# A change to a kernel

A Trainium2 kernel in raw Bass. Each change is traced through the code before it is run; then its result is given, and at the end why.

## The inputs

From the reference program:

~~~python
kernel_name = 'mk_gnn_preln_d4_gnn_r8_35d8ca'
~~~

The reference program's inputs, by name, type and shape:

~~~text
x: float32 [12500, 64]
src: int32 [212500]
dst: int32 [212500]
edge_attr_32: float32 [212500, 32]
L0_gnn_Wh: float32 [4, 64, 64]
L0_gnn_weight: float32 [256, 64]
L1_gnn_W: float32 [64, 128]
L1_gnn_b: float32 [64]
L2_gnn_W1: float32 [64, 128]
L2_gnn_as1: float32 [8, 16]
L2_gnn_ad1: float32 [8, 16]
L2_gnn_b1: float32 [128]
L2_gnn_W2: float32 [128, 128]
L2_gnn_as2: float32 [8, 16]
L2_gnn_ad2: float32 [8, 16]
L2_gnn_b2: float32 [128]
L2_gnn_W3: float32 [128, 64]
L2_gnn_as3: float32 [1, 64]
L2_gnn_ad3: float32 [1, 64]
L2_gnn_b3: float32 [64]
L2_gnn_Wp: float32 [64, 64]
L2_gnn_bp: float32 [64]
L3_gnn_u: float32 [64]
L3_gnn_W1a: float32 [96, 128]
L3_gnn_b1a: float32 [128]
L3_gnn_W1b: float32 [128, 128]
L3_gnn_b1b: float32 [128]
L3_gnn_W1c: float32 [128, 64]
L3_gnn_b1c: float32 [64]
L3_gnn_W2a: float32 [129, 128]
L3_gnn_b2a: float32 [128]
L3_gnn_W2b: float32 [128, 64]
L3_gnn_b2b: float32 [64]
~~~

## The kernel

This version passes the check below. Parts that the changes do not touch are left out, as marked.

~~~python
from contextlib import ExitStack
import numpy as np
import concourse.bass as bass
from concourse import mybir
F32 = mybir.dt.float32
BF16 = mybir.dt.bfloat16
I32 = mybir.dt.int32
ALU = mybir.AluOpType
ACT = mybir.ActivationFunctionType
AX = mybir.AxisListType
P = 128
N = 12500
E = 212500
D = 64
DE = 32
NT = -(-N // P)
NP = NT * P
GT = 16
# ... lines 19 to 21 left out
T = NG * GT
# ... lines 23 to 25 left out
H0 = 4
# ... lines 27 to 31 left out
QUADS = GT // QT
BANK = 512
CHUNK = NT // 7
CHUNKS = [slice(t, t + CHUNK) for t in range(0, NT, CHUNK)]
G4 = range(4)
B2 = range(2)
# ... lines 38 to 40 left out
    def __init__(self, ph, name, per_turn=0, inc=1, ahead=0):
        self.sem, self.per_turn, self.inc, self.ahead = ph.sem(name), per_turn, inc, ahead
# ... lines 43 to 56 left out
    def sb(self, name, shape, dt=F32):
        return self.stack.enter_context(self.nc.sbuf_tensor(f"{self.name}_{name}", shape, dt))
    def ps(self, name, shape, dt=F32):
        return self.stack.enter_context(self.nc.psum_tensor(f"{self.name}_{name}", shape, dt))
    def sem(self, name):
        s = self.nc.alloc_semaphore(f"{self.name}_{name}")
        self.sems.append(s)
        return s
# ... lines 65 to 90 left out
def over(ap, n):
    return ap.unsqueeze(len(ap.shape)).to_broadcast([*ap.shape, n])
# ... lines 93 to 119 left out
class Kernel:
    def __init__(self, nc, ins, out):
        self.nc, self.ins, self.out = nc, ins, out
        self.top = ExitStack()
    def sb(self, name, shape, dt=F32):
        return self.top.enter_context(self.nc.sbuf_tensor(name, shape, dt))
    def dram(self, name, shape, dt=F32):
        return self.nc.dram_tensor(name, shape, dt, kind="Internal").ap()
    def constants(self):
        self.x = self.sb("x", [P, NT, D])
        self.feat = self.sb("feat", [P, NT, 2 * D])
# ... lines 131 to 144 left out
        self.attr_d = self.dram("attr_d", (EP, DE))
# ... lines 146 to 148 left out
        self.attr_copied = self.nc.alloc_semaphore("attr_copied")
        ph = Phase(self.nc, "const")
# ... lines 151 to 166 left out
        def vector(e):
            e.wait_ge(numbered, 2)
            e.tensor_copy(self.iota_free[:, :], iota_i[:, :])
            e.tensor_copy(self.iota_part[:, :], part_i[:, :])
        ph.run(gpsimd=gpsimd, vector=vector)
    def destinations(self, ph, known):
# ... lines 173 to 179 left out
        ps, off_ps = both[:, 0:P], both[:, P:P + 1]
# ... lines 181 to 184 left out
        summed = Tally(ph, "d_summed", 2 * QUADS, ahead=2)
        set_up, opened, scanned, offsets, ve = (ph.sem(k) for k in ("d_set_up", "d_opened", "d_scanned", "d_offsets", "d_ve"))
# ... lines 187 to 235 left out
    def first_pass(self, table, out, last):
        ph = Phase(self.nc, "e0")
# ... lines 238 to 253 left out
        summed = Tally(ph, "summed", U, ahead=U)
# ... lines 255 to 270 left out
        halved = Tally(ph, "halved", U, ahead=2 * QUADS)
# ... lines 272 to 293 left out
        ve, scanned, offsets, tables_made, tables_out, tables_in = (
            ph.sem(k) for k in ("ve", "scanned", "offsets", "tables_made", "tables_out", "tables_in"))
# ... lines 296 to 503 left out
        ph.run(sync=sync, gpsimd=gpsimd, vector=vector, scalar=scalar, tensor=tensor)
    def sort(self):
        ph = Phase(self.nc, "sort0")
        raw = [ph.sb(f"raw{k}", [P, 2, GT], I32) for k in B2]
        pair = [ph.sb(f"pair{k}", [P, GT, 2], I32) for k in B2]
        attr = [ph.sb(f"attr{k}", [P, GT, DE]) for k in B2]
# ... lines 510 to 543 left out
        first, table0, ready, turns = (ph.sem(k) for k in ("first", "table0", "ready", "turns"))
# ... lines 545 to 556 left out
                    e.dma_start(attr[k][:, :, :], self.ins["attr"][g, :, :, :].rearrange("g p t f -> (g p) t f")).then_inc(loaded[k].sem, 16)
        def vector(e):
# ... lines 559 to 563 left out
            def values(it, s):
# ... lines 565 to 568 left out
                e.tensor_tensor_reduce(out=junk[s % 2][:, 1, :], in0=ps_look[s % 2][:, 0:P], in1=hot[s % 2][:, 1, :],
                                       scale=1.0, scalar=0.0, op0=ALU.mult, op1=ALU.add,
# ... lines 571 to 683 left out
        ph.run(sync=sync, vector=vector, tensor=tensor, scalar=scalar, gpsimd=gpsimd, when=self.unsorted)
    def sort_rows(self):
        ph = Phase(self.nc, "sort1")
# ... lines 687 to 728 left out
        first, table0, ready, turns = (ph.sem(k) for k in ("first", "table0", "ready", "turns"))
# ... lines 730 to 738 left out
        def vector(e):
# ... lines 740 to 764 left out
            def values(it, s):
# ... lines 766 to 769 left out
                e.tensor_tensor_reduce(out=junk[s % 2][:, 1, :], in0=ps_look[s % 2][:, 0:P], in1=hot[s % 2][:, 1, :],
                                       scale=1.0, scalar=0.0, op0=ALU.mult, op1=ALU.add,
# ... lines 772 to 891 left out
        ph.run(sync=sync, vector=vector, tensor=tensor, scalar=scalar, gpsimd=gpsimd)
    def carried_pass(self, values, out, last):
        ph = Phase(self.nc, "e1")
# ... lines 895 to 912 left out
        summed = Tally(ph, "summed", U, ahead=U)
# ... lines 914 to 998 left out
        def vector(e):
            e.sem_inc(equaled.sem, equaled.ahead)
            e.sem_inc(added.sem, added.ahead)
            staged(e, dve_step)
        def scalar(e):
            for k in B2:
                e.dma_start(ph.prime(), self.ident[0:16, 0:1]).then_inc(stored[k].sem, 16)
            e.sem_inc(copied.sem, copied.ahead)
            staged(e, act_step)
            for k in B2:
                e.wait_ge(stored[k].sem, stored[k].at(0, NG // 2))
        ph.run(sync=sync, tensor=tensor, vector=vector, scalar=scalar)
    def boundaries(self, s, rows=None, values=None):
        ph = Phase(self.nc, f"bound{s}")
# ... lines 1013 to 1028 left out
        keys_in, keys_out, keys_spread, keys_kept, spans_in, numbered, ve = (
            ph.sem(k) for k in ("keys_in", "keys_out", "keys_spread", "keys_kept", "spans_in", "numbered", "ve"))
# ... lines 1031 to 1085 left out
        ph.run(sync=sync, gpsimd=gpsimd, vector=vector)
    def edge_pass(self, name, kind, table, out, last, values=None, heads=1, ch=D, weights=None):
        ph = Phase(self.nc, name)
        U = len(G4) * QUADS
        gat, attr = kind == "gat", kind == "attr"
# ... lines 1091 to 1112 left out
        summed = Tally(ph, "summed", U, ahead=U)
# ... lines 1114 to 1118 left out
        if attr:
# ... lines 1120 to 1124 left out
            h_t = [ph.sb(f"h_t{k}", [P, QT, P]) for k in B2]
# ... lines 1126 to 1134 left out
        if gat:
# ... lines 1136 to 1140 left out
            score = ph.sb("score", [P, GT, heads])
# ... lines 1142 to 1149 left out
            halved = Tally(ph, "halved", n4)
# ... lines 1151 to 1155 left out
            scores = Tally(ph, "scores", 4 * n4)
            score_up = Tally(ph, "score_up", n4)
            topped = Tally(ph, "topped", n4)
            top_up = Tally(ph, "top_up", n4)
            less = Tally(ph, "less", n4)
            exped = Tally(ph, "exped", n4)
# ... lines 1162 to 1354 left out
        def act_stage(e, it, new, mid, old):
# ... lines 1356 to 1358 left out
            if mid is not None:
                sm = small[mid % 2]
                e.wait_ge(less.sem, less.at(it, mid + 1))
                e.activation(got[buf(mid)][:, :, HF:FG], diff[:, :, :], ACT.Exp).then_inc(exped.sem, 1)
# ... lines 1363 to 1367 left out
            if new is not None:
# ... lines 1369 to 1373 left out
                e.activation(equal_b[new % 2][:, :, :], equal[new % NE][:, :, :], ACT.Copy).then_inc(halved.sem, 1)
# ... lines 1375 to 1383 left out
        def tensor(e):
            e.sem_inc(summed.sem, summed.ahead)
# ... lines 1386 to 1427 left out
        def scalar(e):
# ... lines 1429 to 1437 left out
            else:
                with e.Fori(0, TURNS) as it:
                    for q in range(U + 3):
# ... lines 1441 to 1444 left out
                        if 1 <= q < U + 1:
                            e.wait_ge(first.sem, first.at(it, q))
                            e.wait_ge(second.sem, second.at(it, q - 2))
                            e.activation(h_t[(q - 1) % 2][:, :, :], ps_first[:, :, :], ACT.Relu).then_inc(relued.sem, 1)
# ... lines 1449 to 1452 left out
        ph.run(sync=sync, gpsimd=gpsimd, tensor=tensor, vector=vector, scalar=scalar)
    def finish_sums(self, name, s, out, last, FO, heads=0):
        HF = FO - 2 * heads
        ph = Phase(self.nc, name)
# ... lines 1457 to 1460 left out
        ps = [ph.ps(f"ps{k}", [P, QT, P]) for k in range(8)]
        link = self.links[:, s, :]
        loaded, patch_in, turned, kept, ve, scanned, patched, patch_out = (
            ph.sem(k) for k in ("loaded", "patch_in", "turned", "kept", "ve", "scanned", "patched", "patch_out"))
        quads = [(b0, min(QT, TB - b0)) for b0 in range(0, TB, QT)]
        NQ = len(quads)
        if heads:
            H = slice(0, heads)
            ch = HF // heads
            m_t, s_t, scale, decay, neg = (ph.sb(k, [heads, T]) for k in ("m_t", "s_t", "scale", "decay", "neg"))
# ... lines 1471 to 1474 left out
            picked, maxed, less, exped, weighed, summed, m_up, m_in, s_up, s_in, wide, used = (ph.sem(k) for k in (
# ... lines 1476 to 1501 left out
        def tensor(e):
# ... lines 1503 to 1512 left out
            if heads:
# ... lines 1514 to 1518 left out
                e.wait_ge(weighed, 1)
# ... lines 1520 to 1526 left out
                e.wait_ge(summed, 1)
# ... lines 1528 to 1536 left out
        def scalar(e):
            n = 0
            for to, cols, f in ins:
                for b0, m in quads:
                    n += 1
                    e.wait_ge(turned, n)
                    e.activation(to[0:f, b0 * P:(b0 + m) * P], ps[(n - 1) % NQ][0:f, 0:m, :].rearrange("p a b -> p (a b)"), ACT.Copy).then_inc(kept, 1)
            if heads:
                e.wait_ge(less, 2)
                e.activation(scale[:, :], scale[:, :], ACT.Exp).then_inc(exped, 1)
                e.activation(decay[:, :], decay[:, :], ACT.Exp).then_inc(exped, 1)
                e.wait_ge(m_up, 1)
                e.activation(rows[:, :, HF + heads:FO], small[0], ACT.Copy).then_inc(m_in, 1)
                merge.scalar(e)
                e.wait_ge(s_up, 1)
                e.activation(rows[:, :, HF:HF + heads], small[1], ACT.Copy).then_inc(s_in, 1)
            for b0, m in quads:
                n += 1
                e.wait_ge(turned, n)
                e.activation(rows[:, b0:b0 + m, 0:F], ps[b0 // QT][:, 0:m, 0:F], ACT.Copy).then_inc(kept, 1)
        def vector(e):
# ... lines 1558 to 1578 left out
            e.tensor_tensor(scale[:, :], m_t[:, :], m_run[:, 1:T + 1], ALU.subtract).then_inc(less, 1)
            e.tensor_tensor(decay[:, :], m_run[:, 0:T], m_run[:, 1:T + 1], ALU.subtract).then_inc(ve, 1)
            e.wait_ge(ve, c(1))
            e.tensor_scalar(decay[:, :], decay[:, :], 0.0, None, ALU.min).then_inc(less, 1)
            e.wait_ge(exped, 2)
            e.wait_ge(kept, 2 * NQ)
            e.tensor_tensor(decay[:, :], decay[:, :], link[H, :], ALU.mult).then_inc(weighed, 1)
            e.tensor_tensor(s_t[:, :], s_t[:, :], scale[:, :], ALU.mult).then_inc(ve, 1)
            e.wait_ge(ve, c(1))
            e.wait_ge(weighed, 1)
            e.tensor_tensor_scan(s_run[:, 1:T + 1], decay[:, :], s_t[:, :], 0.0, ALU.mult, ALU.add).then_inc(summed, 1)
# ... lines 1590 to 1596 left out
            e.wait_ge(patch_in, 16)
            def rows_in():
                e.wait_ge(s_in, 1)
                e.wait_ge(kept, ups + NQ)
            merge.vector(e, patch[:, :, :], rows[:, :, 0:HF], rows[:, :, HF:HF + heads], rows[:, :, HF + heads:FO], rows_in)
            e.sem_inc(patched, 1)
        ph.run(sync=sync, gpsimd=gpsimd, tensor=tensor, vector=vector, scalar=scalar)
    def block0(self):
        ins = self.ins
        table0 = self.dram("table0", (NP, D))
        h = self.feat[:, :, 0:D]
        score = self.feat[:, :, D:D + H0]
        n_chunks = len(CHUNKS)
        turned_h = Phase(self.nc, "b0t")
        h_t = turned_h.sb("h_t", [D, NT, P])
# ... lines 1612 to 1625 stand in the diff
                if j == 0:
                    e.dma_start(wh[:, :, :], ins["L0_gnn_Wh"].rearrange("h d e -> d h e")).then_inc(wh_in, 16)
            for i in B2:
                e.dma_start(line[i][:, :], ins["dst_line"][i:i + EP].rearrange("(p t) -> p t", t=T)).then_inc(line_in, 16)
        def gpsimd(e):
            e.dma_start(self.pairs_d.rearrange("(g p t) c -> g p (t c)", p=P, t=GT),
                        ins["pairs"].rearrange("g p t c -> g p (t c)")).then_inc(pairs_copied, 16)
# ... lines 1633 to 1650 stand in the diff
                e.tensor_copy(line_f[i][:, :], line[i][:, :]).then_inc(ve, 1)
            e.wait_ge(ve, 2)
            e.tensor_tensor(falls[:, :], line_f[0][:, :], line_f[1][:, :], ALU.is_gt).then_inc(ve, 1)
# ... lines 1654 to 1686 stand in the diff
                            pattern=[[-1, NT], [0, H0]], channel_multiplier=-NT).then_inc(real, 1)
            e.wait_ge(topped, 1)
# ... lines 1689 to 1694 stand in the diff
            e.tensor_reduce(top[:, :], att[:, :, :].rearrange("p t h -> p h t"), AX.X, ALU.max).then_inc(topped, 1)
            e.wait_ge(top_done, 1)
            e.tensor_tensor(att[:, :, :], att[:, :, :], across(top_all[:, :], NT), ALU.subtract).then_inc(less, 1)
            e.wait_ge(exped, 1)
            e.reduce_sum(total[:, :], att[:, :, :].rearrange("p t h -> p h t"), axis=AX.X).then_inc(totaled, 1)
            e.wait_ge(total_done, 1)
            e.reciprocal(total_all[:, :], total_all[:, :]).then_inc(ve, 1)
# ... lines 1702 to 1720 stand in the diff
        def tensor(e):
            e.wait_ge(wo_in, 16)
            for b in range(PAIRS):
                if b >= 4:
                    e.wait_ge(read, b - 3)
                for i in B2:
                    last_i = e.matmul(ps_o[b % 4][:, i, :], h_t[:, 2 * b + i, :], wo[:, :, :].rearrange("d h e -> d (h e)"),
                                      start=True, stop=True)
                last_i.then_inc(made, 1)
        def sync(e):
            e.dma_start(wo[:, :, :], ins["L0_gnn_weight"].rearrange("(h d) e -> d h e", h=H0)).then_inc(wo_in, 16)
            for j, ts in enumerate(CHUNKS):
                e.wait_ge(summed, ts.stop // 2)
                e.dma_start(nodes(table0)[:, ts, :], y[:, ts, :]).then_inc(y_out, 16)
            e.wait_ge(y_out, n_chunks * 16)
        ph.run(sync=sync, gpsimd=gpsimd, tensor=tensor, vector=vector, scalar=scalar)
# ... lines 1737 to 1744 left out
    def close0_open1(self, out):
        ins = self.ins
        self.table_p, table_q = self.dram("table_p", (NP, D)), self.dram("table_q", (NP, 3 * D), BF16)
        ph = Phase(self.nc, "b0c")
        agg, ex = ph.sb("agg", [P, NT, D]), ph.sb("ex", [P, CHUNK, D])
        w = ph.sb("w", [D, 2, D])
        bias = ph.sb("bias", [P, D])
        own = ph.sb("own", [P, NT, D])
        other = ph.sb("other", [P, NT, 3, D], BF16)
# ... lines 1754 to 1756 left out
        norm = LayerNormChunk(self, ph)
        w_in, tables_out, added = ph.sem("w_in"), ph.sem("tables_out"), ph.sem("added")
        lin = ChunkLinear(self, ph, "lin", self.feat[:, :, 0:D], w[:, :, :].rearrange("i a o -> i (a o)"), 2 * D, 6, norm.ready)
# ... lines 1760 to 1764 left out
        def sync(e):
# ... lines 1766 to 1768 left out
            for j, ts in enumerate(CHUNKS):
                lin.done(e, j)
# ... lines 1771 to 1774 left out
        def gpsimd(e):
            collect.gpsimd(e)
            spread_q.gpsimd(e, lin.done)
            e.wait_ge(tables_q_out, len(CHUNKS) * 16)
            tiles_q.gpsimd(e)
            spread.gpsimd(e, lin.done)
# ... lines 1781 to 1797 left out
        def vector(e):
            collect.vector(e)
            e.wait_ge(w_in, 48)
            def join(j):
                ts = CHUNKS[j]
                collect.ready(e, ts)
                elu.vector(e, agg[:, ts, :], ex[:, :, :])
                e.tensor_tensor(self.x[:, ts, :], self.x[:, ts, :], agg[:, ts, :], ALU.add).then_inc(added, 1)
                e.wait_ge(added, j + 1)
            for j in range(len(CHUNKS) + 1):
                if j < len(CHUNKS):
                    join(j)
                if j:
                    lin.vector(e, j - 1, split)
                if j < len(CHUNKS):
                    norm.vector(e, j)
        def scalar(e):
            for j in range(len(CHUNKS) + 1):
                if j < len(CHUNKS):
                    elu.scalar(e, ex[:, :, :])
                if j:
                    lin.scalar(e, j - 1)
                if j < len(CHUNKS):
                    norm.scalar(e, j)
        ph.run(sync=sync, gpsimd=gpsimd, tensor=tensor, vector=vector, scalar=scalar)
    def block1(self):
        self.sort_rows()
        self.boundaries(1, self.table_p, self.values1)
        ins = self.ins
# ... lines 1827 to 1830 left out
        n_chunks = len(CHUNKS)
        ph = Phase(self.nc, "b1c")
# ... lines 1833 to 1837 left out
        norm = LayerNormChunk(self, ph)
# ... lines 1839 to 1857 left out
        def vector(e):
            opened.clear(e)
            collect.vector(e)
            e.wait_ge(own_in, 16)
            for j in range(n_chunks + 1):
                if j < n_chunks:
                    lin2.vector(e, j, join)
                if j:
                    opened.vector(e, j - 1)
                if j < n_chunks:
                    norm.vector(e, j)
        def scalar(e):
            for j in range(n_chunks + 1):
                if j < n_chunks:
                    lin2.scalar(e, j)
                if j:
                    opened.lin.scalar(e, j - 1)
                if j < n_chunks:
                    norm.scalar(e, j)
        ph.run(sync=sync, gpsimd=gpsimd, tensor=tensor, vector=vector, scalar=scalar)
# ... lines 1878 to 1885 left out
    def gat_next(self, n, heads, ch, tables, out, next_heads, next_ch):
        HF = heads * ch
        FG = next_heads * next_ch + next_heads
        ph = Phase(self.nc, f"g{n}c")
# ... lines 1890 to 1894 left out
        n_chunks = len(CHUNKS)
# ... lines 1896 to 1910 left out
        def vector(e):
            opened.clear(e)
            close.collect.vector(e)
            for j in range(n_chunks + 1):
                if j < n_chunks:
                    close.vector(e, j)
                    elu.vector(e, self.feat[:, CHUNKS[j], 0:HF], close.merge.f[:, :, :])
                    e.sem_inc(closed, 1)
                if j:
                    opened.vector(e, j - 1)
        def scalar(e):
            for j in range(n_chunks + 1):
                if j < n_chunks:
                    close.merge.scalar(e)
                if j:
                    opened.lin.scalar(e, j - 1)
                if j < n_chunks:
                    elu.scalar(e, close.merge.f[:, :, :])
        ph.run(sync=sync, gpsimd=gpsimd, tensor=tensor, vector=vector, scalar=scalar)
        return opened.table, opened.own
    def block23(self):
        ins = self.ins
        H = 2 * D
# ... lines 1934 to 1945 left out
        ph = Phase(self.nc, "g3c")
        close = GatClose(self, ph, 3, 1, D, rows_g, own, out_g)
        norm = LayerNormChunk(self, ph)
# ... lines 1949 to 1957 left out
        closed, ve, squared, measured, rooted, scaled, weights_in, w3_cleared, w3_in, w3_ve = (
            ph.sem(k) for k in ("closed", "ve_l", "squared", "measured", "rooted", "scaled", "weights_in", "w3_cleared", "w3_in", "w3_ve"))
        hid_out = [ph.sem(f"hid_out{k}") for k in B2]
        lin_p = ChunkLinear(self, ph, "lin_p", self.feat[:, :, 0:D], w_p[:, :], D, 1, lambda e, j: e.wait_ge(closed, j + 1))
        lin_a = ChunkLinear(self, ph, "lin_a", self.feat[:, :, 0:D], w_a[:, :], H, 1, norm.ready)
        y = self.feat[:, :, D:2 * D]
        n_chunks = len(CHUNKS)
        def sync(e):
# ... lines 1966 to 1970 left out
            e.dma_start(b[:, :], ins["L3_gnn_b1b"].rearrange("(a n) -> a n", a=1).to_broadcast([3, H])).then_inc(w3_in, 16)
# ... lines 1972 to 1978 left out
            for k in B2:
                e.wait_ge(hid_out[k], (n_chunks + 1 - k) // 2 * 16)
# ... lines 1981 to 1983 left out
        def vector(e):
# ... lines 1985 to 2010 left out
            def add_bias_a(e, i, ts, n, ps):
                j = ts.start // CHUNK
                at = slice(ts.start - CHUNKS[j].start, ts.stop - CHUNKS[j].start)
                e.tensor_tensor(hid[j % 2][:, at, :], ps, across(bias_a[:, :], n), ALU.add).then_inc(lin_a.out, 1)
# ... lines 2015 to 2017 left out
            def normed(j):
# ... lines 2019 to 2021 left out
                e.reduce_sum(length[:, :], sq[:, :, :], axis=AX.X).then_inc(ve, 1)
# ... lines 2023 to 2026 left out
                e.tensor_tensor(y[:, ts, :], y[:, ts, :], over(inv[:, :], D), ALU.mult).then_inc(ve, 1)
# ... lines 2028 to 2036 left out
        def scalar(e):
            def normed(j):
                lin_p.scalar(e, j)
                lin_p.done(e, j)
                e.activation(sq[:, :, :], y[:, CHUNKS[j], :], ACT.Square).then_inc(squared, 1)
                e.wait_ge(measured, j + 1)
                e.activation(root[:, :], length[:, :], ACT.Sqrt).then_inc(rooted, 1)
                norm.scalar(e, j)
            in_steps(lambda j: close.merge.scalar(e), normed, lambda j: lin_a.scalar(e, j))
        ph.run(sync=sync, gpsimd=close.collect.gpsimd, tensor=tensor, vector=vector, scalar=scalar)
# ... lines 2047 to 2050 left out
        ph = Phase(self.nc, "b3c")
# ... lines 2052 to 2056 left out
        share, some = ph.sb("share", [P, NT]), ph.sb("some", [P, NT])
# ... lines 2058 to 2063 left out
        def sync(e):
# ... lines 2065 to 2075 left out
            e.wait_ge(x_out, n_chunks * 16)
# ... lines 2077 to 2080 left out
        def average(e, i, ts, n, ps):
            m, bn = both[:, ts, D:H], bias_n[i % 2][:, 0:n, :]
            e.tensor_tensor(m, ps, over(share[:, ts], D), ALU.mult).then_inc(lin_c.out, 1)
            e.tensor_tensor(bn, across(bias_c[:, :], n), over(some[:, ts], D), ALU.mult).then_inc(lin_c.out, 1)
# ... lines 2085 to 2096 left out
        def vector(e):
            collect.vector(e)
            e.tensor_scalar(share[:, :], self.count[:, 0, :], 1.0, None, ALU.max).then_inc(counted, 1)
            e.tensor_scalar(some[:, :], self.count[:, 0, :], 1.0, None, ALU.min).then_inc(counted, 1)
            e.tensor_copy(both[:, :, 0:D], self.feat[:, :, 0:D]).then_inc(copied, 1)
            e.wait_ge(counted, 2)
            e.reciprocal(share[:, :], share[:, :]).then_inc(counted, 1)
            e.wait_ge(counted, 3)
            e.wait_ge(weights_in, 128)
            e.scalar_tensor_tensor(bias_d[:, :], w_u[:, :], u[:, :], bias_d[:, :], ALU.mult, ALU.add).then_inc(biased, 1)
            e.wait_ge(biased, 1)
            e.wait_ge(copied, 1)
            in_steps(lambda j: lin_c.vector(e, j, average), lambda j: lin_d.vector(e, j, hidden),
                     lambda j: lin_e.vector(e, j, finish))
        def scalar(e):
            in_steps(lambda j: lin_c.scalar(e, j), lambda j: lin_d.scalar(e, j), lambda j: lin_e.scalar(e, j))
        ph.run(sync=sync, gpsimd=collect.gpsimd, tensor=tensor, vector=vector, scalar=scalar)
class Linear:
    def __init__(self, kn, ph, src, weight, cols, steps, ready=None):
        self.src, self.weight, self.cols, self.steps, self.ready, self.ident = src, weight, cols, steps, ready, kn.ident
# ... lines 2117 to 2119 left out
        self.ps_o = [ph.ps(f"lin_ps_o{k}", [P, BANK // cols, cols]) for k in B2]
        self.turned, self.kept, self.made, self.out = (ph.sem(f"lin_{k}") for k in ("turned", "kept", "made", "out"))
        self.batches = [slice(t, min(t + self.B, NT)) for t in range(0, NT, self.B)]
    def tensor(self, e):
        def turn(b):
            ts = self.batches[b]
            if self.ready:
                self.ready(e, ts)
# ... lines 2128 to 2133 left out
        for b, ts in enumerate(self.batches):
            if b + 1 < len(self.batches):
# ... lines 2136 to 2139 left out
            for i in range(ts.stop - ts.start):
                last = e.matmul(self.ps_o[b % 2][:, i, :], self.src_t[b % 2][0:self.K, i, :], self.weight, start=True, stop=True)
            last.then_inc(self.made, 1)
    def scalar(self, e):
        for b, ts in enumerate(self.batches):
            n = ts.stop - ts.start
            e.wait_ge(self.turned, b + 1)
            if b >= 2:
                e.wait_ge(self.made, b - 1)
            e.activation(self.src_t[b % 2][0:self.K, 0:n, :], self.ps_t[b % 2][0:self.K, 0:n, :], ACT.Copy).then_inc(self.kept, 1)
    def vector(self, e, evacuate):
        for b, ts in enumerate(self.batches):
            n = ts.stop - ts.start
            e.wait_ge(self.made, b + 1)
            if b:
                e.wait_ge(self.out, b * self.steps)
            evacuate(e, b, ts, n, self.ps_o[b % 2][:, 0:n, :])
        e.wait_ge(self.out, len(self.batches) * self.steps)
    def done(self, e, t=NT):
        e.wait_ge(self.out, -(-t // self.B) * self.steps)
class ChunkLinear:
    def __init__(self, kn, ph, name, src, weight, cols, steps, ready, bufs=(2, 2), keep=None):
        self.src, self.weight, self.steps, self.ready, self.ident = src, weight, steps, ready, kn.ident
        self.K, self.B = src.shape[2], min(QT, BANK // cols)
        self.n_t, self.n_o = bufs
        self.ps_t = [ph.ps(f"{name}_ps_t{k}", [P, QT, P]) for k in range(self.n_t)]
        self.keep = keep
        self.src_t = [] if keep is not None else [ph.sb(f"{name}_src_t{k}", [P, self.B, P]) for k in range(self.n_t)]
        self.ps_o = [ph.ps(f"{name}_ps_o{k}", [P, BANK // cols, cols]) for k in range(self.n_o)]
        self.turned, self.kept, self.made, self.out = (ph.sem(f"{name}_{k}") for k in ("turned", "kept", "made", "out"))
        self.per = -(-CHUNK // self.B)
    def batches(self, j):
        for i in range(self.per):
            t = CHUNKS[j].start + i * self.B
            yield j * self.per + i, slice(t, min(t + self.B, CHUNKS[j].stop))
    def turned_rows(self, b, ts):
        return self.src_t[b % self.n_t][0:self.K, :, :] if self.keep is None else self.keep[:, ts, :]
    def tensor(self, e, j):
# ... lines 2178 to 2180 left out
            for i, t in enumerate(range(ts.start, ts.stop)):
                last = e.transpose(self.ps_t[b % self.n_t][0:self.K, i, :], self.src[:, t, :], self.ident[:, :])
            last.then_inc(self.turned, 1)
        todo = list(self.batches(j))
        self.ready(e, j)
        turn(*todo[0])
        for n, (b, ts) in enumerate(todo):
            if self.n_t > 1 and n + 1 < len(todo):
                turn(*todo[n + 1])
            e.wait_ge(self.kept, b + 1)
            if b >= self.n_o:
                e.wait_ge(self.out, (b - self.n_o + 1) * self.steps)
            for i in range(ts.stop - ts.start):
                last = e.matmul(self.ps_o[b % self.n_o][:, i, :], self.turned_rows(b, ts)[:, i, :], self.weight,
                                start=True, stop=True)
# ... lines 2196 to 2203 stand in the diff
                e.wait_ge(self.made, b - self.n_t + 1)
            e.activation(self.turned_rows(b, ts)[:, 0:n, :], self.ps_t[b % self.n_t][0:self.K, 0:n, :],
                         ACT.Copy).then_inc(self.kept, 1)
    def vector(self, e, j, evacuate):
        for b, ts in self.batches(j):
            n = ts.stop - ts.start
            e.wait_ge(self.made, b + 1)
            if b:
                e.wait_ge(self.out, b * self.steps)
            evacuate(e, b, ts, n, self.ps_o[b % self.n_o][:, 0:n, :])
        self.done(e, j)
    def done(self, e, j):
        e.wait_ge(self.out, (j + 1) * self.per * self.steps)
class LayerNormChunk:
    def __init__(self, kn, ph):
        self.kn = kn
        self.mean, self.var, self.root, self.inv, self.err = (ph.sb(f"norm_{k}", [P, CHUNK]) for k in ("mean", "var", "root", "inv", "err"))
        self.ve, self.centred, self.squared, self.spread, self.rooted, self.done = (
# ... lines 2222 to 2246 stand in the diff
        e.wait_ge(self.done, j + 1)
class LayerNorm:
    def __init__(self, kn, ph):
        self.x, self.h, self.cen = kn.x, kn.feat[:, :, 0:D], kn.feat[:, :, D:2 * D]
        self.mean, self.var, self.root, self.inv, self.err = (ph.sb(k, [P, NT]) for k in ("mean", "var", "root", "inv", "err"))
        self.ve, self.centred, self.squared, self.spread, self.rooted, self.done = (
            ph.sem(f"norm_{k}") for k in ("ve", "centred", "squared", "spread", "rooted", "done"))
    def vector(self, e):
        c = Count()
        e.reduce_sum(self.mean[:, :], self.x[:, :, :], axis=AX.X).then_inc(self.ve, 1)
        e.wait_ge(self.ve, c(1))
        e.tensor_scalar(self.mean[:, :], self.mean[:, :], 1.0 / D, None, ALU.mult).then_inc(self.ve, 1)
        e.wait_ge(self.ve, c(1))
        e.tensor_tensor(self.cen, self.x[:, :, :], over(self.mean[:, :], D), ALU.subtract).then_inc(self.centred, 1)
        e.wait_ge(self.squared, 1)
        e.reduce_sum(self.var[:, :], self.h, axis=AX.X).then_inc(self.ve, 1)
        e.wait_ge(self.ve, c(1))
        e.tensor_scalar(self.var[:, :], self.var[:, :], 1.0 / D, EPS, ALU.mult, ALU.add).then_inc(self.spread, 1)
        e.wait_ge(self.rooted, 1)
        inverse_root(e, self.ve, c, self.inv[:, :], self.root[:, :], self.var[:, :], self.err[:, :])
        e.scalar_tensor_tensor(self.h, self.cen, 0.0, over(self.inv[:, :], D), ALU.max, ALU.mult).then_inc(self.done, 1)
        e.wait_ge(self.done, 1)
    def scalar(self, e):
        e.wait_ge(self.centred, 1)
        e.activation(self.h, self.cen, ACT.Square).then_inc(self.squared, 1)
        e.wait_ge(self.spread, 1)
        e.activation(self.root[:, :], self.var[:, :], ACT.Sqrt).then_inc(self.rooted, 1)
class Elu:
    def __init__(self, ph):
        self.ve, self.below, self.exped = (ph.sem(f"elu_{k}") for k in ("ve", "below", "exped"))
        self.c, self.calls, self.turns = Count(), Count(), Count()
    def vector(self, e, a, tmp):
        n = self.calls(1)
        e.tensor_scalar(tmp, a, 0.0, None, ALU.min).then_inc(self.below, 1)
        e.wait_ge(self.exped, n)
        e.tensor_scalar(tmp, tmp, -1.0, None, ALU.add).then_inc(self.ve, 1)
        e.wait_ge(self.ve, self.c(1))
        e.scalar_tensor_tensor(a, a, 0.0, tmp, ALU.max, ALU.add).then_inc(self.ve, 1)
        e.wait_ge(self.ve, self.c(1))
    def scalar(self, e, tmp):
        n = self.turns(1)
        e.wait_ge(self.below, n)
        e.activation(tmp, tmp, ACT.Exp).then_inc(self.exped, 1)
class Merge:
    def __init__(self, ph, n, heads, ch):
        self.heads, self.ch = heads, ch
        self.top, self.ea, self.eb, self.sb = (ph.sb(f"mg_{k}", [P, n, heads]) for k in ("m", "a", "b", "s"))
        self.f = ph.sb("mg_f", [P, n, heads * ch])
        self.ve, self.below, self.exped = (ph.sem(f"mg_{k}") for k in ("ve", "below", "exped"))
        self.c, self.calls, self.turns = Count(), Count(), Count()
    def vector(self, e, to, acc, s, m, rows_in=None):
        heads, ch, ve, c = self.heads, self.ch, self.ve, self.c
        HF = heads * ch
        to_acc, to_s, to_m = to[:, :, 0:HF], to[:, :, HF:HF + heads], to[:, :, HF + heads:HF + 2 * heads]
        top, ea, eb, sb, f = self.top[:, :, :], self.ea[:, :, :], self.eb[:, :, :], self.sb[:, :, :], self.f[:, :, :]
# ... lines 2302 to 2308 left out
        e.wait_ge(self.exped, 2 * n)
        e.tensor_tensor(by_head(to_acc, heads), by_head(to_acc, heads), over(ea, ch), ALU.mult).then_inc(ve, 1)
        e.tensor_tensor(by_head(f, heads), by_head(acc, heads), over(eb, ch), ALU.mult).then_inc(ve, 1)
# ... lines 2312 to 2321 left out
    def scalar(self, e):
        n = self.turns(1)
        e.wait_ge(self.below, 2 * n)
        e.activation(self.ea[:, :, :], self.ea[:, :, :], ACT.Exp).then_inc(self.exped, 1)
        e.activation(self.eb[:, :, :], self.eb[:, :, :], ACT.Exp).then_inc(self.exped, 1)
class GatClose:
    def __init__(self, kn, ph, n, heads, ch, table, own, out, ring=2):
        self.kn, self.heads, self.ch, self.HF, self.table, self.own, self.ring = kn, heads, ch, heads * ch, table, own, ring
# ... lines 2330 to 2338 left out
        self.used, self.small_in, self.ve = (ph.sem(k) for k in ("used", "small_in", "ve"))
# ... lines 2340 to 2352 left out
    def vector(self, e, j):
        ts, heads, ch, HF, ve, c = CHUNKS[j], self.heads, self.ch, self.HF, self.ve, self.c
# ... lines 2355 to 2371 left out
        e.tensor_tensor(by_head(f, heads), by_head(a[:, :, 0:HF], heads), over(inv, ch), ALU.mult).then_inc(ve, 1)
# ... lines 2373 to 2375 left out
class Collect:
    def __init__(self, kn, ph, to, s, out, m_from=None):
# ... lines 2378 to 2382 left out
    def vector(self, e):
        for ts in CHUNKS:
            for columns, value in self.parts:
                e.memset(self.to[:, ts, columns], value).then_inc(self.cleared, 1)
    def gpsimd(self, e):
        for j, ts in enumerate(CHUNKS):
# ... lines 2389 to 2391 left out
    def ready(self, e, ts):
        for j in range(ts.start // CHUNK, (ts.stop - 1) // CHUNK + 1):
            e.wait_ge(self.rows_in[j], CHUNK * 16)
class SpreadStarts:
    def __init__(self, kn, ph, s, rows, values, name="rows"):
# ... lines 2397 to 2399 left out
        for j, ts in enumerate(CHUNKS):
# ... lines 2401 to 2403 left out
    def end(self, e):
        e.wait_ge(self.starts_out, NT * 16)
# ... lines 2406 to 2417 left out
class GatOpen:
    def __init__(self, kn, ph, n, heads, ch, K, hid, ready, ring=None):
        self.ins, self.n, self.heads, self.HF, self.hid, self.ring = kn.ins, n, heads, heads * ch, hid, ring
# ... lines 2421 to 2433 left out
        ins, n = self.ins, self.n
# ... lines 2435 to 2438 left out
        ts = CHUNKS[j]
# ... lines 2440 to 2458 left out
    def vector(self, e, j):
        heads, HF, out = self.heads, self.HF, self.lin.out
        FG = HF + heads
        if j == 0:
            e.wait_ge(self.cleared, 1)
            e.wait_ge(self.w_in, 48)
        if self.ring and j >= self.ring:
            e.wait_ge(self.rows_out[j % self.ring], j // self.ring * 16)
        def project(e, b, ts, k, ps):
            at = slice(ts.start - CHUNKS[j].start, ts.stop - CHUNKS[j].start)
            hid, hh = self.hid(j)[:, at, :], self.hid(j)[:, at, 0:HF]
            s_prod, d_prod = self.tmp[0][:, 0:k, :], self.tmp[1][:, 0:k, :]
            e.tensor_copy(hh, ps[:, :, :]).then_inc(out, 1)
            e.wait_ge(out, 5 * b + 1)
            e.tensor_tensor(s_prod, hh, across(self.a_src[:, :], k), ALU.mult).then_inc(out, 1)
            e.wait_ge(out, 5 * b + 2)
            e.reduce_sum(hid[:, :, HF:FG], by_head(s_prod, heads), axis=AX.X).then_inc(out, 1)
            e.tensor_tensor(d_prod, hh, across(self.a_dst[:, :], k), ALU.mult).then_inc(out, 1)
            e.wait_ge(out, 5 * b + 4)
            e.reduce_sum(self.dst[:, ts, 0:heads], by_head(d_prod, heads), axis=AX.X).then_inc(out, 1)
        self.lin.vector(e, j, project)
def inverse_root(e, ve, c, inv, root, square, err):
# ... lines 2481 to 2484 left out
    e.tensor_tensor(err, err, square, ALU.mult).then_inc(ve, 1)
# ... lines 2486 to 2490 left out
def build(nc, ins, out, stop_after=None):
    kn = Kernel(nc, ins, out)
# ... lines 2493 to 2512 left out
def kernel(**inputs):
# ... lines 2514 to 2517 left out
    ins = {k[3:]: nc.dram_tensor(k, v.shape, mybir.dt.from_np(v.dtype), kind="ExternalInput").ap() for k, v in arrays.items()}
# ... lines 2519 to 2522 left out
~~~

## The check

Each version is built for the chip and then run in the instruction-level simulator with its race detector on. The run must end, and the outputs must be finite and agree with the reference within bounds. A version can fail by a data race, a semaphore race, a deadlock, NaN or inf, wrong values, a read of memory that it has not written, or a refusal by the build. The simulator fills memory that was never written with NaN and refuses most reads of bytes that still belong to an earlier tile.

## Change 1, to the kernel above

~~~diff
--- before.py
+++ after.py
@@ -1612,14 +1612,18 @@
         ph = Phase(self.nc, "b0a")
         norm = LayerNormChunk(self, ph)
         wh = ph.sb("wh", [D, H0, D])
-        prod_a = [ph.sb(f"prod{k}", [P, 2, H0, D]) for k in B2]
+        prod_a = [ph.sb(f"prod{k}", [P, 2, H0, D]) for k in G4]
         line = [ph.sb(f"line{k}", [P, T], I32) for k in B2]
         line_f = [ph.sb(f"line_f{k}", [P, T]) for k in B2]
         falls, any_p, any_all = ph.sb("falls", [P, T]), ph.sb("any_p", [P, 1]), ph.sb("any_all", [P, 1])
         wh_in, line_in, pairs_copied, ve, found, agreed = (
             ph.sem(k) for k in ("wh_in", "line_in", "pairs_copied", "ve", "found", "agreed"))
         x_in = [ph.sem(f"x_in{j}") for j in range(n_chunks)]
-        lin_a = ChunkLinear(self, ph, "lin_a", h, wh[:, :, :].rearrange("d h e -> d (h e)"), H0 * D, 2, norm.ready, keep=h_t)
+        lin_a = ChunkLinear(self, ph, "lin_a", h, wh[:, :, :].rearrange("d h e -> d (h e)"), H0 * D, 1, norm.ready, bufs=(2, 4), keep=h_t)
+        half = [ph.sb(f"half{k}", [P, 2, H0, D // 2]) for k in B2]
+        quarter = [ph.sb(f"quarter{k}", [P, 2, H0, D // 4]) for k in G4]
+        halved, quartered, scored = ph.sem("halved"), ph.sem("quartered"), ph.sem("scored")
+        PAIRS = NT // 2
         def sync(e):
             for j, ts in enumerate(CHUNKS):
                 e.dma_start(self.x[:, ts, :], nodes(ins["x"])[:, ts, :]).then_inc(x_in[j], 16)
@@ -1633,18 +1637,38 @@
             e.wait_ge(norm.done, 2)
             e.dma_start(self.attr_d.rearrange("(g p t) f -> g p (t f)", p=P, t=GT),
                         ins["attr"].rearrange("g p t f -> g p (t f)")).then_inc(self.attr_copied, 16)
+            for b in range(PAIRS + 1):
+                if b < PAIRS:
+                    pr = prod_a[b % 4]
+                    e.wait_ge(lin_a.out, b + 1)
+                    if b >= 2:
+                        e.wait_ge(quartered, b - 1)
+                    e.tensor_tensor(half[b % 2][:, :, :, :], pr[:, :, :, 0:D // 2], pr[:, :, :, D // 2:], ALU.add).then_inc(halved, 1)
+                if b:
+                    hf = half[(b - 1) % 2]
+                    e.wait_ge(halved, b)
+                    if b >= 5:
+                        e.wait_ge(scored, b - 4)
+                    e.tensor_tensor(quarter[(b - 1) % 4][:, :, :, :], hf[:, :, :, 0:D // 4], hf[:, :, :, D // 4:], ALU.add).then_inc(quartered, 1)
             e.wait_ge(found, 1)
             e.partition_all_reduce(any_all[:, :], any_p[:, :], P, RMAX).then_inc(agreed, 1)
             e.wait_ge(pairs_copied, 16)
         def tensor(e):
             e.wait_ge(wh_in, 16)
             in_steps(lambda j: None, lambda j: lin_a.tensor(e, j))
-        def scores(e, b, ts, n, ps):
-            pr = prod_a[b % 2]
-            hb = h[:, ts, :].unsqueeze(2).to_broadcast([P, 2, H0, D])
-            e.tensor_tensor(pr[:, :, :, :], ps[:, :, :].rearrange("p t (h e) -> p t h e", h=H0), hb, ALU.mult).then_inc(lin_a.out, 1)
-            e.wait_ge(lin_a.out, 2 * b + 1)
-            e.reduce_sum(score[:, ts, :], pr[:, :, :, :], axis=AX.X).then_inc(lin_a.out, 1)
+        def products(e, j, some):
+            for b, ts in list(lin_a.batches(j))[some]:
+                e.wait_ge(lin_a.made, b + 1)
+                if b >= 4:
+                    e.wait_ge(halved, b - 3)
+                hb = h[:, ts, :].unsqueeze(2).to_broadcast([P, 2, H0, D])
+                e.tensor_tensor(prod_a[b % 4][:, :, :, :], lin_a.ps_o[b % 4][:, :, :].rearrange("p t (h e) -> p t h e", h=H0),
+                                hb, ALU.mult).then_inc(lin_a.out, 1)
+                if b >= 3:
+                    scores(e, b - 3)
+        def scores(e, b):
+            e.wait_ge(quartered, b + 1)
+            e.reduce_sum(score[:, 2 * b:2 * b + 2, :], quarter[b % 4][:, :, :, :], axis=AX.X).then_inc(scored, 1)
         def in_order(e):
             e.wait_ge(line_in, 32)
             for i in B2:
@@ -1654,33 +1678,45 @@
             e.wait_ge(ve, 3)
             e.tensor_reduce(any_p[:, :], falls[:, :], AX.X, ALU.max).then_inc(found, 1)
         def vector(e):
-            for j in range(n_chunks + 1):
-                if j < n_chunks:
-                    e.wait_ge(x_in[j], 16)
-                    norm.vector(e, j)
+            e.wait_ge(x_in[0], 16)
+            norm.vector(e, 0)
+            for j in range(n_chunks):
+                if j + 1 < n_chunks:
+                    e.wait_ge(x_in[j + 1], 16)
+                    norm.centre(e, j + 1)
+                    products(e, j, slice(0, 2))
+                    norm.variance(e, j + 1)
+                    products(e, j, slice(2, 4))
+                    norm.scale(e, j + 1)
+                    products(e, j, slice(4, None))
                 else:
                     in_order(e)
-                if j:
-                    lin_a.vector(e, j - 1, scores)
+                    products(e, j, slice(0, None))
+            for b in range(PAIRS - 3, PAIRS):
+                scores(e, b)
             e.wait_ge(agreed, 1)
             e.tensor_copy(self.unsorted[:, :], any_all[:, :])
         def scalar(e):
-            for j in range(n_chunks + 1):
-                if j < n_chunks:
-                    norm.scalar(e, j)
-                if j:
-                    lin_a.scalar(e, j - 1)
+            norm.scalar(e, 0)
+            for j in range(n_chunks):
+                if j + 1 < n_chunks:
+                    norm.square(e, j + 1)
+                lin_a.scalar(e, j, slice(0, 4))
+                if j + 1 < n_chunks:
+                    norm.square_root(e, j + 1)
+                lin_a.scalar(e, j, slice(4, None))
         ph.run(sync=sync, gpsimd=gpsimd, tensor=tensor, vector=vector, scalar=scalar)
         ph = Phase(self.nc, "b0b")
         top, top_all, total, total_all = (ph.sb(k, [P, H0]) for k in ("top", "top_all", "total", "total_all"))
         att = ph.sb("att", [P, NT, H0])
         wo = ph.sb("wo", [D, H0, D])
-        prod_b = [ph.sb(f"prod{k}", [P, 2, H0, D]) for k in B2]
+        prod_b = [ph.sb(f"prod{k}", [P, 2, H0, D]) for k in G4]
+        halves = [ph.sb(f"halves{k}", [P, 2, 2, D]) for k in B2]
         ps_o = [ph.ps(f"ps_o{k}", [P, 2, H0 * D]) for k in G4]
         y = self.feat[:, :, D:2 * D]
-        wo_in, real, topped, top_done, less, exped, totaled, total_done, ve, weighed, made, read, summed, y_out = (
+        wo_in, real, topped, top_done, less, exped, totaled, total_done, ve, weighed, made, read, halved, summed, y_out = (
             ph.sem(k) for k in ("wo_in", "real", "topped", "top_done", "less", "exped", "totaled", "total_done", "ve",
-                                "weighed", "made", "read", "summed", "y_out"))
+                                "weighed", "made", "read", "halved", "summed", "y_out"))
         PAIRS = NT // 2
         def gpsimd(e):
             e.affine_select(out=att[:, :, :], in_=score, compare_op=ALU.is_gt, fill=-BIG, base=N,
@@ -1689,6 +1725,17 @@
             e.partition_all_reduce(top_all[:, :], top[:, :], P, RMAX).then_inc(top_done, 1)
             e.wait_ge(totaled, 1)
             e.partition_all_reduce(total_all[:, :], total[:, :], P, RADD).then_inc(total_done, 1)
+            for b in range(PAIRS + 1):
+                if b < PAIRS:
+                    pr = prod_b[b % 4]
+                    e.wait_ge(read, b + 1)
+                    if b >= 2:
+                        e.wait_ge(summed, b - 1)
+                    e.tensor_tensor(halves[b % 2][:, :, :, :], pr[:, :, 0:2, :], pr[:, :, 2:4, :], ALU.add).then_inc(halved, 1)
+                if b:
+                    half = halves[(b - 1) % 2]
+                    e.wait_ge(halved, b)
+                    e.tensor_tensor(y[:, 2 * b - 2:2 * b, :], half[:, :, 0, :], half[:, :, 1, :], ALU.add).then_inc(summed, 1)
         def vector(e):
             c = Count()
             e.wait_ge(real, 1)
@@ -1702,19 +1749,13 @@
             e.wait_ge(ve, c(1))
             e.tensor_tensor(att[:, :, :], att[:, :, :], across(total_all[:, :], NT), ALU.mult).then_inc(weighed, 1)
             e.wait_ge(weighed, 1)
-            for b in range(PAIRS + 1):
-                if b < PAIRS:
-                    ts = slice(2 * b, 2 * b + 2)
-                    e.wait_ge(made, b + 1)
-                    if b >= 2:
-                        e.wait_ge(summed, b - 1)
-                    e.tensor_tensor(prod_b[b % 2][:, :, :, :], ps_o[b % 4][:, :, :].rearrange("p t (h e) -> p t h e", h=H0),
-                                    over(att[:, ts, :], D), ALU.mult).then_inc(read, 1)
-                if b:
-                    ts = slice(2 * b - 2, 2 * b)
-                    e.wait_ge(read, b)
-                    e.reduce_sum(y[:, ts, :], prod_b[(b - 1) % 2][:, :, :, :].rearrange("p t h e -> p t e h"),
-                                 axis=AX.X).then_inc(summed, 1)
+            for b in range(PAIRS):
+                ts = slice(2 * b, 2 * b + 2)
+                e.wait_ge(made, b + 1)
+                if b >= 4:
+                    e.wait_ge(halved, b - 3)
+                e.tensor_tensor(prod_b[b % 4][:, :, :, :], ps_o[b % 4][:, :, :].rearrange("p t (h e) -> p t h e", h=H0),
+                                over(att[:, ts, :], D), ALU.mult).then_inc(read, 1)
         def scalar(e):
             e.wait_ge(less, 1)
             e.activation(att[:, :, :], att[:, :, :], ACT.Exp, scale=float(D) ** -0.5).then_inc(exped, 1)
@@ -2196,8 +2237,8 @@
             last.then_inc(self.made, 1)
             if self.n_t == 1 and n + 1 < len(todo):
                 turn(*todo[n + 1])
-    def scalar(self, e, j):
-        for b, ts in self.batches(j):
+    def scalar(self, e, j, some=slice(0, None)):
+        for b, ts in list(self.batches(j))[some]:
             n = ts.stop - ts.start
             e.wait_ge(self.turned, b + 1)
             if b >= self.n_t:
@@ -2222,25 +2263,38 @@
             ph.sem(f"norm_{k}") for k in ("ve", "centred", "squared", "spread", "rooted", "done"))
         self.c = Count()
     def vector(self, e, j):
+        self.centre(e, j)
+        self.variance(e, j)
+        self.scale(e, j)
+    def centre(self, e, j):
         ts, c = CHUNKS[j], self.c
-        x, h, cen = self.kn.x[:, ts, :], self.kn.feat[:, ts, 0:D], self.kn.feat[:, ts, D:2 * D]
+        x, cen = self.kn.x[:, ts, :], self.kn.feat[:, ts, D:2 * D]
         e.reduce_sum(self.mean[:, :], x, axis=AX.X).then_inc(self.ve, 1)
         e.wait_ge(self.ve, c(1))
         e.tensor_scalar(self.mean[:, :], self.mean[:, :], 1.0 / D, None, ALU.mult).then_inc(self.ve, 1)
         e.wait_ge(self.ve, c(1))
         e.tensor_tensor(cen, x, over(self.mean[:, :], D), ALU.subtract).then_inc(self.centred, 1)
+    def variance(self, e, j):
+        ts, c = CHUNKS[j], self.c
         e.wait_ge(self.squared, j + 1)
-        e.reduce_sum(self.var[:, :], h, axis=AX.X).then_inc(self.ve, 1)
+        e.reduce_sum(self.var[:, :], self.kn.feat[:, ts, 0:D], axis=AX.X).then_inc(self.ve, 1)
         e.wait_ge(self.ve, c(1))
         e.tensor_scalar(self.var[:, :], self.var[:, :], 1.0 / D, EPS, ALU.mult, ALU.add).then_inc(self.spread, 1)
+    def scale(self, e, j):
+        ts, c = CHUNKS[j], self.c
+        h, cen = self.kn.feat[:, ts, 0:D], self.kn.feat[:, ts, D:2 * D]
         e.wait_ge(self.rooted, j + 1)
         inverse_root(e, self.ve, c, self.inv[:, :], self.root[:, :], self.var[:, :], self.err[:, :])
         e.scalar_tensor_tensor(h, cen, 0.0, over(self.inv[:, :], D), ALU.max, ALU.mult).then_inc(self.done, 1)
         e.wait_ge(self.done, j + 1)
     def scalar(self, e, j):
+        self.square(e, j)
+        self.square_root(e, j)
+    def square(self, e, j):
         ts = CHUNKS[j]
         e.wait_ge(self.centred, j + 1)
         e.activation(self.kn.feat[:, ts, 0:D], self.kn.feat[:, ts, D:2 * D], ACT.Square).then_inc(self.squared, 1)
+    def square_root(self, e, j):
         e.wait_ge(self.spread, j + 1)
         e.activation(self.root[:, :], self.var[:, :], ACT.Sqrt).then_inc(self.rooted, 1)
     def ready(self, e, j):
~~~

### Trace

1. Hunks in the diff's order, phase b0a first unless named.
- Setup: `prod_a` grows from 2 to 4 slots. `lin_a` goes to 1 step per batch with `bufs=(2, 4)`. New SBUF `half` (2), `quarter` (4); new semaphores `halved`, `quartered`, `scored`.
- GpSimd: a halving loop over `PAIRS` is added after `e.wait_ge(norm.done, 2)` and the attr copy, before `e.wait_ge(found, 1)`.
- Vector helpers: `scores` is split into `products` (PSUM read, into `prod_a`) and `scores` (reduction of `quarter`).
- Vector and scalar bodies: the layer norm of chunk j+1 is interleaved with the products of chunk j.
- Phase b0b: `prod_b` grows to 4, `halves` (2) and `halved` are new; GpSimd takes over the sum over heads.
- `ChunkLinear.scalar` gains `some`; `LayerNormChunk` is cut into `centre`, `variance`, `scale`, `square`, `square_root`.

2. Sizes. N = 12500 gives NT = 98, CHUNK = 14 and 7 chunks. `lin_a` has 256 columns, so BANK // cols = 2. `score[:, 2 * b:2 * b + 2, :]` and `prod_a` of 2 tiles fit B = 2, hence `per` = 7 and 49 batches = PAIRS. Each `ps_o` slot is 2 × 256 × 4 = 2048 bytes, one bank, and each `ps_t` is at most a bank for QT of 4, so 2 + 4 = 6 of 8 banks. SBUF growth: prod 2 × 2048, half 2 × 1024, quarter 4 × 512, together 8 KiB. Several constants are left out, so no total is formed.

3. Do the new operands suit their engines? GpSimd reads `prod_a`, `half`, `prod_b`, `halves`, all SBUF fp32, and writes `half`, `quarter`, `halves`, `y`, also SBUF. The Trainium skill's PSUM page bars GpSimd from PSUM, and none of these is there. Each `products` instruction takes one PSUM input, `lin_a.ps_o`, and one SBUF input, `h`.

4. Can the tensor engine overwrite `ps_o` while vector reads it? Batch 4 waits `out >= (4 - 4 + 1) * 1 = 1`, and `products` increments `lin_a.out` once per batch on the reading instruction. Batch 48 waits for 45, which covers batch 44, the previous holder of slot 0. The single step agrees with the new constant.

5. Slot reuse in the helper buffers. `prod_a[b % 4]`: batch 4 waits `halved >= 1`, and the first add has then read slot 0. `half[b % 2]`: trip 2 waits `quartered >= 1`. `quarter`: trip b = 5 writes slot 0 again for batch 4, after `scored >= 1`. These waits name the last reader of each slot.

6. Vector order, first trips. `norm.vector(e, 0)` runs centre, variance, scale of chunk 0. Scalar starts with `norm.scalar(e, 0)`: `square` waits centred 1 and `square_root` waits spread 1. Vector then gets rooted 1, and `norm.done` becomes 1 in `scale(0)`. Then j = 0: `norm.centre(e, 1)` sets centred 2; `products(e, 0, slice(0, 2))` handles b = 0 and 1.

7. Are matmuls 0 to 3 available then? Tensor's `ready(0)` needs done 1, which is there. Scalar runs `square(1)` on centred 2, then `lin_a.scalar(e, 0, slice(0, 4))` for b = 0 to 3. Its b = 2 waits made 1 and b = 3 waits made 2; neither needs `out`, as tensor's `b >= self.n_o` is false below 4. So made can reach 4. Vector passes b = 0 and 1 with `out` = 2, then `norm.variance(e, 1)` finds squared 2 and sets spread 2.

8. Next is `products(e, 0, slice(2, 4))`: b = 2 and b = 3. At b = 2 no `scores` call is made. At b = 3 the product is issued, `out` becomes 4, and `if b >= 3: scores(e, b - 3)` calls `scores(e, 0)`, which waits `quartered >= 1`. Who increments `quartered`? Only the GpSimd loop, at trip b = 1.

9. Has GpSimd entered its loop by then? Its stream issues the pairs copy, then executes `e.wait_ge(norm.done, 2)`, then the attr copy, then `for b in range(PAIRS + 1):`. So the loop lies behind done 2. `done` is incremented only in `scale`, once per call: `ALU.max, ALU.mult).then_inc(self.done, 1)`. After `scale(0)` it is 1. The second increment belongs to `norm.scale(e, j + 1)` at j = 0, which vector's stream holds after `products(e, j, slice(2, 4))`.

10. The cycle is closed. Vector stands at `e.wait_ge(quartered, 1)` with done = 1; GpSimd stands at `e.wait_ge(norm.done, 2)` with quartered = 0. Can anything on another engine raise either? Scalar increments squared, rooted and kept; tensor turned and made; sync its DMA semaphores. None touches `done` or `quartered`. Can GpSimd pass its wait? Each engine has one instruction stream, and a wait in it holds what follows. In the old code GpSimd took no part in the score work, so vector reached done 2 without it.

11. Could another failure come earlier? Before this point vector has rewritten `mean` after `wait_ge(self.done, 1)`, and has written only `cen` of chunk 1, columns D:2D of other tiles than chunk 0's `h`. `square(1)` writes the h columns of chunk 1 only, and scores have not yet been written. No unordered access appears among these.

12. Remaining hunks, briefly. In b0b, `prod_b` batch 4 waits `halved >= 1`; `halves` trip 2 waits `summed >= 1`; the `y` store still waits `summed` of ts.stop // 2, such as 7 for chunk 0. GpSimd's loop there follows the two reductions that vector needs first, so no similar knot shows. The norm split keeps the order of `c` when `vector` is called whole.

13. Weighing: the cycle depends on stream order alone, so it is met on every schedule, in the first interleaved chunk of b0a. The slot waits of steps 4 and 5 hold but are never tested past batch 3. The forecast is that vector and GpSimd stop for ever, vector waiting for `quartered` 1 and GpSimd for `norm.done` 2.

Verdict before the run: it deadlocks (chance of passing: 3 in 100).

### Result

The version deadlocked.

~~~text
DeadlockException: Deadlock detected!
simulate(): machine quiescent with 13 timeline(s) still parked — deadlock:
  Core 0: DVE waits for PL, PL waits for DVE.
  The program has branches, so an instruction said to be still to come may never run.
  Core 0: DVE is stuck at I-969 (TensorReduce, kernel.py:1671): b0a_quartered (Sem125) is 0 and must be >= 1. PL I-117 (TensorTensor, kernel.py:1652) would add 1, but comes 3 instructions after I-111, where PL is stuck; 48 more instructions would add to it.
  Core 0: PL is stuck at I-111 (DMACopy, kernel.py:1638): b0a_norm_done (Sem106) is 1 and must be >= 2. DVE I-981 (TensorScalarPtr, kernel.py:2288) would add 1, but comes 6 instructions afte
~~~

## Trying a fix

Steps 8 to 10 found this cycle: DVE I-969 is `scores(e, 0)`, with `b0a_quartered` 0 of 1, and PL I-111 is the attr copy behind `norm.done` 1 of 2. The copy touches none of the norm's operands, so count 1, reached before any products, suffices.

~~~diff
--- before.py
+++ after.py
@@ -1635,5 +1635,5 @@
             e.dma_start(self.pairs_d.rearrange("(g p t) c -> g p (t c)", p=P, t=GT),
                         ins["pairs"].rearrange("g p t c -> g p (t c)")).then_inc(pairs_copied, 16)
-            e.wait_ge(norm.done, 2)
+            e.wait_ge(norm.done, 1)
             e.dma_start(self.attr_d.rearrange("(g p t) f -> g p (t f)", p=P, t=GT),
                         ins["attr"].rearrange("g p t f -> g p (t f)")).then_inc(self.attr_copied, 16)
~~~

`norm.scale` of chunk 0 supplies count 1 before vector reaches a product, so GpSimd enters its loop and trip 1 raises `quartered`. Later trips need only products already issued, and the slot counts of 2 and 4 hold past batch 3. The copy merely starts earlier and no space is added. What remains is a fault past the first chunk, in left-out tensor lines or in b0b, which was never reached. Chance of passing: 88 in 100.

The patched version passed the check.

The run confirms that vector and GpSimd now pass chunk 0 and that both phases end with right values; the patched version was not run on a chip. The patch cures the fault. "Later trips need only products already issued" is false: from trip 5 they also wait for `scored`. It gives up one chunk of the attr copy's delay. The copy and its old wait could instead stand after the loop, before `e.wait_ge(found, 1)`; that was not run.

## Why change 1 failed

Each engine's stream passes its waits in order, so a wait placed before a loop delays every increment inside that loop; the rule comes from the code and the message. Before the change the wait for the second `done` was harmless, because in b0a vector waited on nothing from GpSimd until `agreed`. A chip would hang too, since the semaphores and streams are the same; not run.

The trace in hindsight. The forecast was right, and by the real cause; steps 8 to 10 decided it. Recounted: 98 tiles, 7 chunks of 14, 7 batches per chunk, 49 batches, 8 KiB of SBUF growth in b0a; all agree. Step 13 is false in one clause: step 4's waits are met past batch 3. With `out` at 4 and `spread` at 2, the printed lines let scalar and tensor finish chunk 0 (the waits inside `turn` are left out), and tensor passes the `out` waits of batches 4 to 6 (1, 2 and 3) before it stands at `ready` for chunk 1; step 5's waits are never reached. Step 11's list of writes is too short: vector has by then also rewritten `var`, after `done` 1, and filled `prod_a`; neither makes an unordered access. Step 2's bank count rests partly on the left-out value of QT. The patched version passes with the slot waits of steps 4, 5 and 12 unchanged, which settles that they hold in the simulator, not on a chip.

To carry over. When work is added to an engine's stream behind an existing wait, and another engine now waits on that work, check that no increment which the old wait needs lies, directly or through further engines, behind the new wait.
